# A change to a kernel

A Trainium2 kernel in raw Bass. Each change is traced through the code before it is run; then its result is given, and at the end why.

## The inputs

From the reference program:

~~~python
kernel_name = 'mk_flamingo_gated_d2_seqx_r4_41f237'
~~~

The reference program's inputs, by name, type and shape:

~~~text
x: float32 [2, 1024, 256]
ctx_1024: float32 [2, 77, 256]
fside_BxSxS2_0: float32 [2, 1024, 77]
g_xattn: float32 [2]
g_ffn: float32 [2]
L0_xattn_w_q: float32 [256, 256]
L0_xattn_w_k: float32 [256, 256]
L0_xattn_w_v: float32 [256, 256]
L0_xattn_w_o: float32 [256, 256]
L0_ffn_w1: float32 [1024, 256]
L0_ffn_w2: float32 [256, 1024]
L1_xattn_Wq: float32 [256, 256]
L1_xattn_bq: float32 [256]
L1_xattn_Wk: float32 [256, 256]
L1_xattn_bk: float32 [256]
L1_xattn_Wv: float32 [256, 256]
L1_xattn_bv: float32 [256]
L1_xattn_Wo: float32 [256, 256]
L1_xattn_bo: float32 [256]
L1_xattn_distance_scaling: float32 []
L1_ffn_router_w: float32 [8, 256]
L1_ffn_router_b: float32 [8]
L1_ffn_w1: float32 [8, 256, 1024]
L1_ffn_b1: float32 [8, 1024]
L1_ffn_w2: float32 [8, 1024, 256]
L1_ffn_b2: float32 [8, 256]
L1_ffn_gamma: float32 [256]
L1_ffn_beta: float32 [256]
~~~

## The kernel

This version passes the check below. Parts that the changes do not touch are left out, as marked.

~~~python
import numpy as np
from contextlib import ExitStack
import concourse.bass as bass
from concourse import mybir
F32, F16 = mybir.dt.float32, mybir.dt.float16
ALU = mybir.AluOpType
ACT = mybir.ActivationFunctionType
AX = mybir.AxisListType
B, S, D, H, KEYS, HID = 2, 1024, 256, 16, 77, 1024
HD = D // H
N = B * S
NT = N // 128
UR = 256
NU = N // UR
UPB = NU // B
DK = D // 128
FK = HID // 128
HH = H // 2
TPH = 5
KR = -(-HH * KEYS // TPH)
KC = KR * TPH
VW = HD + 1
VH0 = [t * KR // KEYS for t in range(TPH)]
VHN = [min(HH, ((t + 1) * KR - 1) // KEYS + 1) - VH0[t] for t in range(TPH)]
SLOTS = max(VHN)
M0 = 128 - 2 * H
SX = 16.0
SW = 16.0
SY = SX * SW
SK = 16.0
SSC = SY * SK / HD ** -0.5
SM = 1024.0
SV = 64.0
SONE = SV / SX
SHIFT = 8.0
MAGIC = 1.5 * 2.0 ** 23
EPS = 1e-5
def build(nc, io):
    es = ExitStack()
    with es:
        def sb(name, shape, dt=F32):
            return es.enter_context(nc.sbuf_tensor(name, shape, dt))
        def sem(name):
            return es.enter_context(nc.semaphore(name))
# ... lines 45 to 73 left out
        bq_c = sb("bq_c", [128, DK]); bk_c = sb("bk_c", [128, DK]); b1_c = sb("b1_c", [128, FK])
        bqs = sb("bqs", [128, DK]); bks = sb("bks", [128, DK]); b1s = sb("b1s", [128, FK])
        bv_r = sb("bv_r", [1, D])
        orow = sb("orow", [128, 2, D])
        NSC = 5
# ... lines 79 to 107 left out
        oT = [sb(f"oT_{p}", [128, 2, DK, UR], F16) for p in ("hi", "lo")]
        xn = sb("xn", [128, 2, 2, D]); xnk = tw_raw[:, :, :].rearrange("p a (t d) -> p (a t) d", d=D)
        xq = sb("xq", [128, 2, 2, D], F16)
        st = sb("st", [128, 4, 2, 6]); mv = sb("mv", [128, 4, 2, 2]); lns = sb("lns", [128, 4, 6, 2])
# ... lines 112 to 114 left out
        ham = sb("ham", [128, 4, 2]); dq2 = sb("dq2", [128, NT])
        hqT = wspace[:, 1].rearrange("p a b c -> p (a b c)").bitcast(F16).rearrange("p (a j c r) -> p a j c r", a=2, j=2, c=FK)
        eh32 = h32[:, :, :].rearrange("p a (b c r) -> p (a b) c r", b=2, c=2)
        ehT = [t[:, 0:2 * FK * UR].rearrange("p (a c r) -> p a c r", a=2, c=FK) for t in pp]
        y32, xgb = [hq1[:, i, :].rearrange("p (a j d) -> p a j d", a=2, j=2) for i in (0, 1)]
        def psum(name, banks):
            return es.enter_context(nc.psum_tensor(name, [128, banks, 512], F32))
        psD2, psBE, psR, psS = psum("psD", 2), psum("psBE", 2), psum("psR", 2), psum("psS", 2)
        psD = [psD2[:, i, :] for i in range(2)]
        psQ, psG = psR[:, 0, :], psS[:, 0, :]
        psT = [psS[:, 1, :], psR[:, 1, :]]
        def hps(n):
            return (psD2, psR)[n % 2][:, :, :].rearrange("p b c -> p (b c)")
        def hTps(j):
            return (psT[0], psBE[:, 0, :])[j][:, :].bitcast(F16)[:, 0:FK * 128].rearrange("p (c r) -> p c r", c=FK)
        def xT_bank(u):
            return psBE[:, 1, :] if u < NU - 3 else psT[0]
        def eps_(n):
            return (psD2[:, 0, :], psD2[:, 1, :], psQ, psT[1])[n % 4]
        d_x = [sem(f"d_x{u}") for u in range(NU)]
        d_ctx = sem("d_ctx"); d_row = sem("d_row"); d_col = sem("d_col")
        d_w = {k: sem(f"d_w{k[1]}{k[0]}") for k in wraw}
        d_tw1 = sem("d_tw1"); d_tw2 = sem("d_tw2"); d_ew1 = sem("d_ew1"); d_ew2 = sem("d_ew2")
        d_dist = sem("d_dist")
        d_out = [sem(f"d_out{i}") for i in (0, 1)]
        s_const = sem("s_const")
# ... lines 141 to 150 left out
        class Stage:
            def __init__(self, tag, names):
                self.s = {n: sem(f"{n}_{tag}") for n in names.split()}
            def __getitem__(self, n):
                return self.s[n]
        A = [Stage(f"a{l}", "pq pm pmT psc ppv poT pwo pxT qhi qlo mx ms mTc exp phi plo norm oTh oTl res app xn q1 xTh xTl")
             for l in (0, 1)]
        F = Stage("f0", "pm1 phT pm2 pxT gelu amax q1 hq hTc res xn xb xTh xTl")
        E = Stage("f1", "pm1 pm2 relu hlo y xgb xb out")
        L0 = Stage("l0", "xn pxT xTh xTl")
        C_ONES, C_ID, C_HMASK, C_SEL, C_VM, C_MIND, C_ID16, C_IDM = range(1, 9)
        def ge(eng, s, n):
            if n > 0:
                eng.wait_ge(s, n)
        def parts(tile, u):
            return [t[:, :, u * UR:(u + 1) * UR] for t in tile]
        block = es.enter_context(nc.Block())
        @block.sync
# ... lines 169 to 196 left out
        def _(pool):
            def link(i):
                n_pool[0] += 1
                i.then_inc(c_pool, 1)
                pool.wait_ge(c_pool, n_pool[0])
            def diag(t, v):
                link(nc.gpsimd.memset(t[:, :], 0.0))
                nc.gpsimd.affine_select(out=t[:, :], in_=t[:, :], compare_op=ALU.not_equal, fill=v, base=0,
                                        pattern=[[-1, 128]], channel_multiplier=1).then_inc(s_const, 1)
            def keys_low(l):
                pool.wait_ge(s_ks, l + 1)
                for c in range(DK):
                    for b in range(B):
                        i = nc.gpsimd.tensor_tensor(
                            kt[l][1][:, c, b, 0:HH * KEYS].rearrange("p (h k) -> p h k", h=HH),
                            ksp[1][:, c:c + 1, b * KEYS:(b + 1) * KEYS].to_broadcast([128, HH, KEYS]),
                            hmask[:, :].unsqueeze(2).to_broadcast([128, HH, KEYS]), ALU.mult)
                i.then_inc(s_ktl, 1)
            def rsqrt(n):
                pool.wait_ge(s_var, n + 1)
                nc.gpsimd.tensor_tensor(lns[:, n % 4, 1, :], lns[:, n % 4, 0, :], mhalf[:, :], ALU.pow).then_inc(s_rs, 1)
            nc.gpsimd.memset(epsc[:, 1:2], 1e-9)
            nc.gpsimd.memset(epsc[:, 3:4], MAGIC)
            def normalise(n, out, u, scale):
                rsqrt(n)
                g = lns[:, n % 4, :, :]
                pool.wait_ge(s_rs, n + 1)
                link(nc.gpsimd.tensor_tensor(g[:, 2, :], g[:, 1, :], g[:, 1, :], ALU.mult))
                link(nc.gpsimd.tensor_tensor(g[:, 3, :], g[:, 0, :], g[:, 2, :], ALU.mult))
                link(nc.gpsimd.tensor_scalar(g[:, 4, :], g[:, 3, :], -0.5 * scale, 1.5 * scale, ALU.mult, ALU.add))
                link(nc.gpsimd.tensor_tensor(g[:, 5, :], g[:, 4, :], g[:, 1, :], ALU.mult))
                link(nc.gpsimd.tensor_tensor(out, xs[:, 2 * u:2 * u + 2, :],
                                             mv[:, n % 4, :, 0:1].to_broadcast([128, 2, D]), ALU.subtract))
                return nc.gpsimd.tensor_tensor(out, out, g[:, 5, :].unsqueeze(2).to_broadcast([128, 2, D]), ALU.mult)
# ... lines 231 to 259 left out
            for u in (2, 3):
                pool.wait_ge(L0["pxT"], u - 1)
                normalise(u, xn[:, u % 2, :, :], u, SX).then_inc(L0["xn"], 1)
            keys_low(0)
            selv = selm[0:KEYS, 1, 0:HH * KEYS].rearrange("p (h k) -> p h k", h=HH)
# ... lines 265 to 277 left out
            def plo_unit(l, u):
                a = A[l]
                for r in range(5):
                    n = 5 * u + r
                    pool.wait_ge(a["phi"], n + 1)
                    ge(pool, a["ppv"], 2 * (u - 1))
                    nc.gpsimd.tensor_tensor(pl[:, u % 2, 2 * r:2 * r + 2, :], p32[:, n % 4, :, :],
                                            ph[:, u % 2, 2 * r:2 * r + 2, :], ALU.subtract).then_inc(a["plo"], 1)
            for s in range(NU + 3):
                if 1 <= s < 3:
                    for u in (2 * s + 2, 2 * s + 3):
                        pool.wait_ge(L0["pxT"], u - 1)
                        normalise(u, xn[:, u % 2, :, :], u, SX).then_inc(L0["xn"], 1)
                if 0 <= s - 1 < NU:
                    plo_unit(0, s - 1)
                u = s - 3
                if 0 <= u < NU:
                    if u == 0:
                        pool.wait_ge(L0["pxT"], NU)
                    ge(pool, A[0]["xn"], 2 * u - 2)
                    normalise(NU + u, xn[:, u % 2, :, :], u, 1.0).then_inc(A[0]["app"], 1)
            pool.wait_ge(s_gsc, 3)
            for u in range(NU):
                if u == 0:
                    pool.wait_ge(A[0]["xn"], 2 * NU)
                if u == 3:
                    pool.wait_ge(A[0]["psc"], 5 * NU)
                    keys_low(1)
                ge(pool, F["pxT"], u - 1)
                normalise(2 * NU + u, xn[:, u % 2, :, :], u, SX).then_inc(F["xn"], 1)
                nc.gpsimd.tensor_tensor(xs[:, 2 * u:2 * u + 2, :], xs[:, 2 * u:2 * u + 2, :],
                                        orow[:, 0:1, :].to_broadcast([128, 2, D]), ALU.add).then_inc(F["xb"], 1)
            pool.wait_ge(s_tw, 8)
            for s in range(NU + 3):
# ... lines 312 to 314 left out
                if 0 <= u < NU:
                    normalise(3 * NU + u, xnk[:, 2 * u:2 * u + 2, :], u, SX).then_inc(A[1]["xn"], 1)
            for u in range(NU):
                pool.wait_ge(A[1]["res"], u + 1)
# ... lines 319 to 321 left out
                i.then_inc(E["xgb"], 1)
                pool.wait_ge(A[1]["pxT"], u + 1)
                nc.gpsimd.tensor_tensor(xnk[:, 2 * u:2 * u + 2, :], xnk[:, 2 * u:2 * u + 2, :],
                                        orow[:, 1:2, :].to_broadcast([128, 2, D]), ALU.add).then_inc(E["xb"], 1)
                rsqrt(4 * NU + u)
        @block.scalar
        def _(act):
# ... lines 329 to 336 left out
            def tables_kv(l):
                act.wait_ge(s_kp, l + 1)
                ge(act, s_ks, l)
                for c in range(DK):
                    src = psQ[:, c * 256:c * 256 + B * KEYS]
                    if l == 0:
                        i = a_(k32[:, c, :], src, ACT.Copy, scale=SK)
                    else:
                        i = a_(k32[:, c, :], src, ACT.Identity, scale=SK, bias=bks[:, c:c + 1])
                i.then_inc(s_k32, 1)
                act.wait_ge(s_vp, l + 1)
                ge(act, s_v, l)
                a_(v32[:, :, :], psT[1][0:KEYS, :].rearrange("p (b d) -> p b d", b=B), ACT.Copy, scale=SV).then_inc(s_v32, 1)
            def xT_hi(stage, u, bank=psT[1]):
                act.wait_ge(stage["pxT"], u + 1)
                a_(xT[0][:, :, u * UR:(u + 1) * UR], bank[:, :].rearrange("p (c r) -> p c r", c=DK),
                   ACT.Copy).then_inc(stage["xTh"], 1)
            act.wait_ge(s_const, C_ONES)
            a_(epsc[:, 0:1], epsc[:, 1:2], ACT.Copy)
# ... lines 356 to 392 left out
            def expert_weights(s, r):
                raw, w, d = ((ew1_raw, ew1, d_ew1), (ew2_raw, ew2, d_ew2))[s - 2]
                if r == 1:
                    act.wait_ge(d, 16)
                n = w[0].shape[1] // 2
                i = r // 3
                a_(w[0][:, i * n:(i + 1) * n, :], raw[:, i * n:(i + 1) * n, :], ACT.Copy, scale=SW).then_inc(s_sph, 1)
            def attn_slot(l, s):
                a = A[l]
                u = s - 1
                if 0 <= u < NU:
                    act.wait_ge(a["pmT"], u + 1)
                    ge(act, a["psc"], 5 * (u - 1))
                    o = mT[M0:, u % 2, :] if l == 0 else bmT[M0:, u * UR:(u + 1) * UR]
                    a_(o, psT[1][0:2 * H, 0:UR // 2].bitcast(F16), ACT.Copy).then_inc(a["mTc"], 1)
                u = s
                if u < NU:
                    act.wait_ge(a["pq"], u + 1)
                    ge(act, a["psc"], 5 * (u - 1))
                    for c in range(DK):
                        if l == 0:
                            i = a_(q[0][:, u % 2, c, :], psQ[:, c * UR:(c + 1) * UR], ACT.Copy)
                        else:
                            i = a_(q[0][:, u % 2, c, :], psQ[:, c * UR:(c + 1) * UR], ACT.Identity, bias=bqs[:, c:c + 1])
                    i.then_inc(a["qhi"], 1)
                for r in range(6):
                    if l == 0:
                        setup(s, r)
                    if l == 1 and s in (2, 3) and r in (1, 4):
                        expert_weights(s, r)
                    u = s - 1
                    n = 5 * u + r
                    if r < 5 and 0 <= u < NU:
                        act.wait_ge(a["psc"], n + 1)
                        ge(act, a["plo"], n - 3)
                        a_(p32[:, n % 4, :, :], psD[n % 2][0:KR, :].rearrange("p (t r) -> p t r", t=2),
                           ACT.Exp, scale=1.0 / SSC).then_inc(a["exp"], 1)
                    if r > 0 and 0 <= u < NU:
                        n -= 1
                        act.wait_ge(a["exp"], n + 1)
                        ge(act, a["ppv"], 2 * (u - 1))
                        a_(ph[:, u % 2, 2 * r - 2:2 * r, :], p32[:, n % 4, :, :], ACT.Copy).then_inc(a["phi"], 1)
                    u = s - 3
                    if r == 2 and 0 <= u < NU:
                        act.wait_ge(a["poT"], u + 1)
                        ge(act, a["pwo"], u - 1)
                        a_(oT[0][:, u % 2, :, :], psT[0][:, :].rearrange("p (c r) -> p c r", c=DK),
                           ACT.Copy).then_inc(a["oTh"], 1)
                    u = s - 5
                    if r == 1 and l == 0 and 0 <= u < NU:
                        act.wait_ge(a["xn"], 2 * u + 1)
                        for j in (0, 1):
                            i = a_(xn[:, u % 2, j, :], xn[:, u % 2, j, :], ACT.Identity, scale=am[:, 2, j:j + 1],
                                   bias=epsc[:, 3:4])
                        i.then_inc(a["q1"], 1)
                u = s - 5
                if 0 <= u < NU:
                    if l == 0:
                        act.wait_ge(a["pxT"], u + 1)
                        a_(xT[0][:, :, u * UR:(u + 1) * UR],
                           psT[0][:, 0:256].bitcast(F16).rearrange("p (c r) -> p c r", c=DK),
                           ACT.Copy).then_inc(a["xTh"], 1)
                    else:
                        xT_hi(a, u, psT[0])
            def ternary_first(s):
                f = F
                if s == 0:
                    act.wait_ge(s_bias, 2)
                u = s
                if u < NU:
                    for j in (0, 1):
                        n = 2 * u + j
                        act.wait_ge(f["pm1"], n + 1)
                        if u > 0:
                            act.wait_ge(f["amax"], u)
                            act.wait_ge(f["q1"], 2 * u)
                        a_(h32[:, j, :], hps(n), ACT.Gelu, scale=dq1[:, n:n + 1]).then_inc(f["gelu"], 1)
                u = s - 1
                if 0 <= u < NU:
                    for j in (0, 1):
                        act.wait_ge(f["phT"], 2 * u + j + 1)
                        ge(act, f["pm2"], u - 1)
                        a_(hqT[:, u % 2, j, :, :], hTps(j), ACT.Copy).then_inc(f["hTc"], 1)
            def ternary_second(s):
                f = F
                u = s
                if u < NU:
                    for j in (0, 1):
                        n = 2 * u + j
                        act.wait_ge(f["amax"], u + 1)
                        ge(act, f["hq"], n - 1)
                        a_(hq1[:, j, :], h32[:, j, :], ACT.Identity, scale=ham[:, 2, j:j + 1], bias=epsc[:, 3:4]).then_inc(f["q1"], 1)
                u = s - 4
                if 0 <= u < NU:
                    xT_hi(f, u, xT_bank(u))
            def ternary_slot(s):
                ternary_first(s)
                ternary_second(s)
            def expert_hidden(u):
                e = E
                if u == 0:
                    act.wait_ge(s_spl, 8)
                for r in range(4):
                    n = 4 * u + r
# ... lines 497 to 503 left out
            def expert_out(u):
                pass
            for s in range(NU + 1):
                attn_slot(0, s)
                if s < 3:
                    xT_hi(L0, 2 * s + 3, psT[0])
                if s == 0:
                    act.wait_ge(d_dist, 32)
                    a_(distN[:, :, :], distN[:, :, :], ACT.Ln, bias=epsc[:, 1:2]).then_inc(s_ln, 1)
                    a_(distT[:, :], distT[:, :], ACT.Ln, bias=epsc[0:KEYS, 1:2]).then_inc(s_ln, 1)
                if s == NU:
                    tables_kv(1)
            for s in range(4):
                ternary_first(s)
                attn_slot(0, NU + 1 + s)
                ternary_second(s)
            for s in range(4, NU + 1):
                ternary_slot(s)
            attn_slot(1, 0)
            ternary_slot(NU + 1)
            attn_slot(1, 1)
            ternary_slot(NU + 2)
            attn_slot(1, 2)
# ... lines 527 to 543 left out
        def _(dve):
            v = nc.vector
            def link(i):
                n_dve[0] += 1
                i.then_inc(c_dve, 1)
                dve.wait_ge(c_dve, n_dve[0])
            def stats(n, src, eps=EPS):
                for j in (0, 1):
                    i = v.bn_stats(st[:, n % 4, j, :], src[:, j, :])
                link(i)
                for j in (0, 1):
                    i = v.bn_aggr(mv[:, n % 4, j, :], st[:, n % 4, j, :])
                link(i)
                v.tensor_scalar(lns[:, n % 4, 0, :], mv[:, n % 4, :, 1], eps, None, ALU.add).then_inc(s_var, 1)
            def refine(n, scale):
                g = lns[:, n % 4, :, :]
                dve.wait_ge(s_rs, n + 1)
                link(v.tensor_tensor(g[:, 2, :], g[:, 1, :], g[:, 1, :], ALU.mult))
                link(v.tensor_tensor(g[:, 3, :], g[:, 0, :], g[:, 2, :], ALU.mult))
                link(v.tensor_scalar(g[:, 4, :], g[:, 3, :], -0.5 * scale, 1.5 * scale, ALU.mult, ALU.add))
                link(v.tensor_tensor(g[:, 5, :], g[:, 4, :], g[:, 1, :], ALU.mult))
                return g[:, 5, :]
            def apply(n, out, src, r):
                for j in (0, 1):
                    i = v.tensor_scalar(out[:, j, :], src[:, j, :], mv[:, n % 4, j, 0:1], r[:, j:j + 1],
                                        ALU.subtract, ALU.mult)
                return i
            def xT_lo(stage, u, bank=psT[1]):
                dve.wait_ge(stage["xTh"], u + 1)
                v.tensor_tensor(xT[1][:, :, u * UR:(u + 1) * UR], bank[:, :].rearrange("p (c r) -> p c r", c=DK),
                                xT[0][:, :, u * UR:(u + 1) * UR], ALU.subtract).then_inc(stage["xTl"], 1)
            def split_keys(l):
                dve.wait_ge(s_k32, l + 1)
                ge(dve, s_ktl, l)
                link(v.tensor_copy(ksp[0][:, :, :], k32[:, :, :]))
                v.tensor_tensor(ksp[1][:, :, :], k32[:, :, :], ksp[0][:, :, :], ALU.subtract).then_inc(s_ks, 1)
            def keys_high(l, i):
                c, b = divmod(i, B)
                if l == 1 and i == 0:
                    dve.wait_ge(A[0]["psc"], 5 * NU)
                v.tensor_tensor(kt[l][0][:, c, b, 0:HH * KEYS].rearrange("p (h k) -> p h k", h=HH),
                                ksp[0][:, c:c + 1, b * KEYS:(b + 1) * KEYS].to_broadcast([128, HH, KEYS]),
                                hmask[:, :].unsqueeze(2).to_broadcast([128, HH, KEYS]), ALU.mult).then_inc(s_kt, 1)
# ... lines 587 to 601 left out
            def ln0_stats(u):
                dve.wait_ge(d_x[u], 16)
                stats(u, xs[:, 2 * u:2 * u + 2, :])
            def ln0_apply(u, r):
                ge(dve, L0["pxT"], u - 1)
                apply(u, xn[:, u % 2, :, :], xs[:, 2 * u:2 * u + 2, :], r).then_inc(L0["xn"], 1)
            def split_low(k, raw, hl):
                dve.wait_ge(s_sph, k)
                v.scalar_tensor_tensor(hl[1][:, :, :], raw[:, :, :], SW, hl[0][:, :, :],
                                       ALU.mult, ALU.subtract).then_inc(s_spl, 1)
# ... lines 612 to 625 left out
            def ln0_steps(s, r):
                u = 2 * s + 2 + r // 3
                if r % 3 == 2 and u + 2 < NU:
                    ln0_stats(u + 2)
                if r == (3 if s == 0 else 5):
                    xT_lo(L0, 2 * s + 2, psT[0])
# ... lines 632 to 649 left out
            def ternary_scales():
                dve.wait_ge(s_wsp, 1)
                link(v.tensor_scalar(ws[:, :], psG[:, 0:2], 1.0 / (D * HID), EPS, ALU.mult, ALU.max))
                v.tensor_scalar(ws127[:, :], ws[:, :], 1.0 / 127.0, None, ALU.mult)
                v.reciprocal(wrs[:, :], ws[:, :]).then_inc(s_ws, 1)
            def ternary_round(k, i):
                raw, w = [t[:, :, :].rearrange("p c n -> p (c n)")[:, i * 512:(i + 1) * 512]
                          for t in ((tw1_raw, tw1), (tw2_raw, tw2))[k]]
                dve.wait_ge(s_tr, 4 * k + i + 1)
                link(v.tensor_scalar(raw, raw, MAGIC, 1.0, ALU.subtract, ALU.min))
                v.tensor_scalar(w, raw, -1.0, None, ALU.max).then_inc(s_tw, 1)
            def bias_low(i):
                c = slice(i * N // 2, (i + 1) * N // 2)
                dve.wait_ge(s_bt, i + 1)
                v.scalar_tensor_tensor(bT[1][:, c], distT[:, c], dcol[0:KEYS, 0:1], bT[0][:, c], ALU.mult,
                                       ALU.subtract).then_inc(s_bias, 1)
            def expert_weights_low(k, i):
                raw, w = ((ew1_raw, ew1), (ew2_raw, ew2))[k]
                c = slice(i * w[0].shape[1] // 2, (i + 1) * w[0].shape[1] // 2)
                dve.wait_ge(s_sph, 4 + 2 * k + i + 1)
                v.scalar_tensor_tensor(w[1][:, c, :], raw[:, c, :], SW, w[0][:, c, :], ALU.mult,
                                       ALU.subtract).then_inc(s_spl, 1)
            def quantise(l, u, step):
                a = A[l]
                if step == 0:
                    dve.wait_ge(a["app"], u + 1)
                    link(v.tensor_reduce(am[:, 0, :], xn[:, u % 2, :, :], AX.X, ALU.max, apply_absolute_value=True))
                    link(v.tensor_scalar(am[:, 1, :], am[:, 0, :], EPS, None, ALU.max))
                    link(v.reciprocal(am[:, 3, :], am[:, 1, :]))
                    ge(dve, a["q1"], u)
                    v.tensor_scalar(dq1[:, 2 * u:2 * u + 2], am[:, 1, :], ws127[:, 0:1], None, ALU.mult)
                    v.tensor_scalar(am[:, 2, :], am[:, 3, :], 127.0, None, ALU.mult).then_inc(a["xn"], 1)
                else:
                    dve.wait_ge(a["q1"], u + 1)
                    ge(dve, a["pxT"], u - 1)
                    v.tensor_scalar(xq[:, u % 2, :, :], xn[:, u % 2, :, :], MAGIC, None, ALU.subtract).then_inc(a["xn"], 1)
            def later_stages(l, s):
                if l == 0 and 4 <= s < 8:
                    for i in (0, 1):
                        ternary_round(*divmod(2 * (s - 4) + i, 4))
                if l == 0 and s in (5, 6):
                    split_low(s - 2, wraw[1, "qo"[s - 5]], whl[1, "qo"[s - 5]])
                if l == 0 and s in (6, 7):
                    bias_low(s - 6)
                if l == 1 and 3 <= s < 7:
                    expert_weights_low(*divmod(s - 3, 2))
            def attn_slot(l, s, guess0):
                a = A[l]
                u = s
                if u < NU:
                    dve.wait_ge(a["qhi"], u + 1)
                    for c in range(DK):
                        if l == 0:
                            i = v.tensor_tensor(q[1][:, u % 2, c, :], psQ[:, c * UR:(c + 1) * UR], q[0][:, u % 2, c, :], ALU.subtract)
                        else:
                            i = v.scalar_tensor_tensor(q[1][:, u % 2, c, :], psQ[:, c * UR:(c + 1) * UR], bqs[:, c:c + 1],
                                                       q[0][:, u % 2, c, :], ALU.add, ALU.subtract)
                    i.then_inc(a["qlo"], 1)
                for r in range(6):
                    j, k = divmod(r, 3)
                    if s < NU:
                        n = 6 * s + r
                        hn = (6, 6, 4)[k]
                        dve.wait_ge(a["pm"], n + 1)
                        v.tensor_reduce(mx[:, s % 2, j, 6 * k:6 * k + hn],
                                        psBE[:, n % 2, 0:hn * KEYS].rearrange("p (h k) -> p h k", h=hn),
                                        AX.X, ALU.max).then_inc(a["mx"], 1)
                    u = s - 3
                    if r == 2 and 0 <= u < NU:
                        dve.wait_ge(a["oTh"], u + 1)
                        v.tensor_tensor(oT[1][:, u % 2, :, :], psT[0][:, :].rearrange("p (c r) -> p c r", c=DK),
                                        oT[0][:, u % 2, :, :], ALU.subtract).then_inc(a["oTl"], 1)
                    if l == 0 and s < 3:
                        ln0_steps(s, r)
                    if l == 0 and r == 3 and 0 <= s - 5 < NU:
                        quantise(l, s - 5, 1)
                    if l == 0 and s == 1 and r in (0, 2, 5):
                        small_columns(r)
                    if s == 1 and 1 <= r < 5:
                        if l == 0 and r == 1:
                            dve.wait_ge(s_const, C_VM)
                        tables_v(l, r)
# ... lines 732 to 752 left out
                if 0 <= u < NU:
                    for j in (0, 1):
                        dve.wait_ge(a["ppv"], 2 * u + j + 1)
                        ge(dve, a["poT"], u - 1)
                        bank = psBE[:, j, 0:H * VW].rearrange("p (h c) -> p h c", c=VW)
                        link(v.reciprocal(rec[:, j, :], bank[:, :, HD]))
                        v.tensor_tensor(o32[:, u % 2, j, :].rearrange("p (h d) -> p h d", h=H), bank[:, :, 0:HD],
                                        rec[:, j, :].unsqueeze(2).to_broadcast([128, H, HD]), ALU.mult).then_inc(a["norm"], 1)
                u = s - 5
                if l == 1 and 0 <= u < NU:
                    xT_lo(a, u, psT[0])
                later_stages(l, s)
            def ternary_first(s):
                f = F
                u = s
                if u < NU:
                    g = ham
                    for j in (0, 1):
                        n = 2 * u + j
                        dve.wait_ge(f["gelu"], n + 1)
                        i = v.tensor_reduce(g[:, 0, j:j + 1], h32[:, j, :], AX.X, ALU.max, apply_absolute_value=True)
                    link(i)
                    link(v.tensor_scalar(g[:, 1, :], g[:, 0, :], EPS, None, ALU.max))
                    link(v.reciprocal(g[:, 3, :], g[:, 1, :]))
                    ge(dve, f["q1"], 2 * u)
                    v.tensor_scalar(dq2[:, 2 * u:2 * u + 2], g[:, 1, :], ws127[:, 1:2], gate[:, 2:3], ALU.mult, ALU.mult)
                    v.tensor_scalar(g[:, 2, :], g[:, 3, :], 127.0, None, ALU.mult).then_inc(f["amax"], 1)
            def ternary_second(s):
                f = F
                u = s
                if u < NU:
                    for j in (0, 1):
                        n = 2 * u + j
                        dve.wait_ge(f["q1"], n + 1)
                        ge(dve, f["phT"], n - 3)
                        v.tensor_scalar(hq[:, u % 2, j, :], hq1[:, j, :], MAGIC, None, ALU.subtract).then_inc(f["hq"], 1)
                u = s - 2
                if 0 <= u < NU:
                    x_u = xs[:, 2 * u:2 * u + 2, :]
                    dve.wait_ge(f["pm2"], u + 1)
                    for j in (0, 1):
                        n = 2 * u + j
                        i = v.scalar_tensor_tensor(x_u[:, j, :], psG[:, j * D:(j + 1) * D], dq2[:, n:n + 1],
                                                   x_u[:, j, :], ALU.mult, ALU.add)
                    i.then_inc(f["res"], 1)
                    dve.wait_ge(f["res"], u + 1)
                    stats(2 * NU + u, x_u)
                u = s - 4
                if 0 <= u < NU:
                    xT_lo(f, u, xT_bank(u))
            def ternary_slot(s):
                ternary_first(s)
                ternary_second(s)
            def expert_hidden(u):
                e = E
                dve.wait_ge(A[1]["ppv"], min(2 * (NU - 1 + u), 2 * NU))
                for r in range(4):
                    n = 4 * u + r
                    dve.wait_ge(e["relu"], n + 1)
                    ge(dve, e["pm2"], u - 1)
                    link(v.tensor_copy(ehT[0][:, u % 2, 2 * r:2 * r + 2, :], eh32[:, n % 4, :, :]))
                    v.tensor_tensor(ehT[1][:, u % 2, 2 * r:2 * r + 2, :], eh32[:, n % 4, :, :],
                                    ehT[0][:, u % 2, 2 * r:2 * r + 2, :], ALU.subtract).then_inc(e["hlo"], 1)
# ... lines 816 to 831 left out
            for s in range(NU + 1):
                attn_slot(0, s, NU)
                if s < 3:
                    xT_lo(L0, 2 * s + 3, psT[0])
                if s == 0:
                    split_low(2, wraw[0, "o"], whl[0, "o"])
                    tables_v(0, 0)
                if s == 2:
                    ternary_scales()
            for s in range(4):
                ternary_first(s)
                attn_slot(0, NU + 1 + s, NU)
                ternary_second(s)
            for s in range(4, NU + 1):
                ternary_slot(s)
                if s == 4:
                    split_keys(1)
                if 5 <= s < 9:
                    keys_high(1, s - 5)
                if s == 7:
# ... lines 852 to 874 left out
        def _(pe):
            mm, tr = nc.tensor.matmul, nc.tensor.transpose
            def x_transposes(src, done, bank=psT[1]):
                for j in (0, 1):
                    for c in range(DK):
                        i = tr(bank[:, c * UR + j * 128:c * UR + j * 128 + 128], src[:, j, c * 128:(c + 1) * 128], id32[:, :])
                i.then_inc(done, 1)
            def tables_kv(l):
                pe.wait_ge(d_ctx, 16)
                pe.wait_ge(d_w[l, "k"], 16)
                if l == 1:
                    pe.wait_ge(A[0]["qlo"], NU)
                    pe.wait_ge(A[0]["mTc"], NU)
                for c in range(DK):
                    for k in range(DK):
                        i = mm(psQ[:, c * 256:c * 256 + B * KEYS], wraw[l, "k"][:, k, c * 128:(c + 1) * 128],
                               ctxT[:, k, :], start=(c == 0 and k == 0), stop=(c == k == DK - 1))
                i.then_inc(s_kp, 1)
                pe.wait_ge(d_w[l, "v"], 16)
                if l == 1:
                    pe.wait_ge(d_col, 16 * 4)
                for b in range(B):
                    o = psT[1][0:KEYS, b * D:(b + 1) * D]
                    for k in range(DK):
                        i = mm(o, ctxT[:, k, b * KEYS:(b + 1) * KEYS], wraw[l, "v"][:, k, :],
                               start=(b == 0 and k == 0), stop=(b == 1 and k == DK - 1 and l == 0))
                    if l == 1:
                        i = mm(o, ones32[0:1, 0:KEYS], bv_r[:, :], start=False, stop=(b == 1))
                i.then_inc(s_vp, 1)
            def tables_vo(l, k):
                b, hf = divmod(k, 2)
                if k == 0:
                    pe.wait_ge(s_v, l + 1)
                    if l == 1:
                        pe.wait_ge(F["res"], NU)
                else:
                    pe.wait_ge(s_vo, 8 * l + 2 * k - 1)
                for p in (0, 1):
                    for t in range(TPH):
                        h0 = hf * HH + VH0[t]
                        i = mm(psG[0:KR, p * 240 + t * 48:p * 240 + t * 48 + 48], sel[:, t * KR:(t + 1) * KR],
                               vsp[p][:, b, h0 * HD:(h0 + SLOTS) * HD], start=(p == 0 and t == 0), stop=(p == 1 and t == TPH - 1))
                i.then_inc(s_vop, 1)
            def ln0_transposes(u):
                pe.wait_ge(L0["xn"], u + 1)
                if u == 1:
                    pe.wait_ge(s_v32, 1)
                if u > 1:
                    pe.wait_ge(L0["xTh"], u)
                    pe.wait_ge(L0["xTl"], u)
                x_transposes(xn[:, u % 2, :, :], L0["pxT"], psT[1] if u == 1 else psT[0])
            tables_kv(0)
# ... lines 927 to 954 left out
            def maxima(l, u, r):
                a, b = A[l], u // UPB
                j, k = divmod(r, 3)
                n = 6 * u + r
                if r == 0:
                    pe.wait_ge(a["qhi"], u + 1)
                    if u == 0:
                        pe.wait_ge(s_kt, 4 * l + 4)
                ge(pe, a["mx"], n - 1)
                if r < 2:
                    ge(pe, a["norm"], 2 * u - 4)
                hn = (6, 6, 4)[k]
                first = True
                if l == 1:
                    mm(psBE[:, n % 2, 0:hn * KEYS], idm[:, :],
                       bN[:, 2 * u + j:2 * u + j + 1, :].to_broadcast([128, hn, KEYS]), start=True, stop=False)
                    first = False
                for hf, c0, c1, o0 in (((0, 0, 6, 0),), ((0, 6, 8, 0), (1, 0, 4, 2)), ((1, 4, 8, 0),))[k]:
                    i = mm(psBE[:, n % 2, o0 * KEYS:(o0 + c1 - c0) * KEYS], q[0][:, u % 2, hf, j * 128:(j + 1) * 128],
                           kt[l][0][:, hf, b, c0 * KEYS:c1 * KEYS], start=first, stop=(k != 1 or hf == 1))
                    first = False
                i.then_inc(a["pm"], 1)
            def values(l, u):
# ... lines 978 to 981 left out
                pe.wait_ge(a["plo"], 5 * u + 5)
                pe.wait_ge(a["mx"], min(6 * (u + 3), 6 * NU))
                for j in (0, 1):
                    rows_ = slice(j * 128, (j + 1) * 128)
                    for hf in (0, 1):
                        for t in range(TPH):
                            h0, hn = hf * HH + VH0[t], VHN[t]
                            o = psBE[:, j, h0 * VW:(h0 + hn) * VW]
                            ov = o.rearrange("p (s c) -> p s c", c=VW)
                            w, wl = vo[l][:, b, hf, t, 0:hn, :], vlo[l][:, b, hf, t, 0:hn, :]
# ... lines 992 to 1013 left out
            def queries(l, u):
                a = A[l]
                ge(pe, a["qhi"], u)
                ge(pe, a["qlo"], u)
                xh, xl = parts(xT, u)
                w = whl[l, "q"]
                for c in range(DK):
                    for k in range(DK):
                        for x_, w_ in ((xh, 0), (xl, 0), (xh, 1)):
                            i = mm(psQ[:, c * UR:(c + 1) * UR], w[w_][:, k, c * 128:(c + 1) * 128], x_[:, k, :],
                                   start=(c == 0 and k == 0 and x_ is xh and w_ == 0), stop=(c == k == DK - 1 and w_ == 1))
                i.then_inc(a["pq"], 1)
            def input_transposed(l, u):
                a, s = A[l], u + 5
                if not 0 <= u < NU:
                    return
                ge(pe, a["oTh"], min(s - 2, NU))
                ge(pe, a["oTl"], min(s - 2, NU))
                pe.wait_ge(a["xn"], (2 if l == 0 else 1) * (u + 1))
                ge(pe, a["xTh"], u)
                if l == 1:
                    ge(pe, a["xTl"], u)
                if l == 0:
                    ge(pe, F["hTc"], 2 * (s - NU - 1) - 1)
                    for j in (0, 1):
                        for c in range(DK):
                            i = tr(psT[0][:, (c * UR + j * 128) // 2:(c * UR + j * 128) // 2 + 64].bitcast(F16),
                                   xq[:, u % 2, j, c * 128:(c + 1) * 128], id16[:, :])
                    i.then_inc(a["pxT"], 1)
                else:
                    x_transposes(xnk[:, 2 * u:2 * u + 2, :], a["pxT"], psT[0])
            def outputs_transposed(l, u):
                a = A[l]
                if not 0 <= u < NU:
                    return
                if u == 0:
                    pe.wait_ge((L0, F)[l]["xTl"], NU)
                pe.wait_ge(a["norm"], 2 * u + 2)
                if l == 0:
                    ge(pe, F["hTc"], 2 * (u - NU + 2) - 1)
                ge(pe, a["xTh"], u - 2)
                if l == 1:
                    ge(pe, a["xTl"], u - 2)
                ge(pe, a["oTh"], u)
                ge(pe, a["oTl"], u)
                for j in (0, 1):
                    for c in range(DK):
                        i = tr(psT[0][:, c * UR + j * 128:c * UR + j * 128 + 128],
                               o32[:, u % 2, j, c * 128:(c + 1) * 128], id32[:, :])
                i.then_inc(a["poT"], 1)
            def attn_slot(l, s):
                    a = A[l]
                    u = s - 1
                    if 0 <= u < NU:
                        pe.wait_ge(a["ms"], u + 1)
                        ge(pe, a["mTc"], u)
                        if l == 0 and u == 0:
                            pe.wait_ge(s_const, C_ID16)
                            pe.wait_ge(L0["xTl"], 2)
                        for j in (0, 1):
                            i = tr(psT[1][0:2 * H, j * 64:(j + 1) * 64].bitcast(F16), mhl[:, u % 2, j, :], id16[:, :])
                        i.then_inc(a["pmT"], 1)
                    if s < NU:
                        before(l, s)
                        queries(l, s)
                    for r in range(6):
                        if r < 5 and 0 <= s - 1 < NU:
                            scores(l, s - 1, r)
                        if s < NU:
                            maxima(l, s, r)
                        if r == 1:
                            outputs_transposed(l, s - 3)
                        if s == 1 and 1 <= r < 5:
                            tables_vo(l, r - 1)
                        if l == 0 and s < 3 and r == (1 if s == 0 else 3):
                            ln0_transposes(2 * s + 2)
                    if 0 <= s - 3 < NU:
                        if s == 3 and l == 0:
                            pe.wait_ge(s_spl, 2)
                            pe.wait_ge(s_ws, 1)
                        project(l, s - 3)
                    input_transposed(l, s - 5)
                    if 0 <= s - 2 < NU:
                        values(l, s - 2)
                    if l == 0 and s < 3:
                        ln0_transposes(2 * s + 3)
            def before(l, u):
                pe.wait_ge((L0, F)[l]["xTl"], u + 1)
                if u == 0:
                    pe.wait_ge(s_spl, (1, 4)[l])
                    if l == 0:
                        pe.wait_ge(s_k32, 1)
                    if l == 1:
                        pe.wait_ge(s_const, C_IDM)
                        pe.wait_ge(s_bias, 2)
                        pe.wait_ge(F["hTc"], 2 * NU)
                        pe.wait_ge(F["xTl"], NU - 3)
                        pe.wait_ge(F["gelu"], 2 * NU)
                if u == 2 and l == 0:
                    pe.wait_ge(s_abs, 2)
                    pe.wait_ge(s_vo, 8)
                    mm(psG[:, 0:2], ones32[:, :], wsum[:, :], start=True, stop=True).then_inc(s_wsp, 1)
            def ternary_first(s):
                f = F
                if s == 0:
                    pe.wait_ge(s_tw, 8)
                    pe.wait_ge(A[0]["exp"], 5 * NU)
                    pe.wait_ge(A[0]["mTc"], NU)
                    pe.wait_ge(s_k32, 2)
                    pe.wait_ge(s_v32, 2)
                if s == 1:
                    pe.wait_ge(A[0]["norm"], 2 * NU)
                if s == 2:
                    pe.wait_ge(A[0]["res"], NU)
                u = s
                if u < NU:
                    for j in (0, 1):
                        n = 2 * u + j
                        pe.wait_ge(A[0]["xTh"], u + 1)
                        ge(pe, f["gelu"], n - 1)
                        for c in (0, 1):
                            for k in range(DK):
                                i = mm(hps(n)[:, c * 512:(c + 1) * 512], xT[0][:, k, n * 128:(n + 1) * 128],
                                       tw1[:, k, c * 512:(c + 1) * 512], start=(k == 0), stop=(k == DK - 1))
                        i.then_inc(f["pm1"], 1)
                u = s - 1
                if 0 <= u < NU:
                    for j in (0, 1):
                        n = 2 * u + j
                        pe.wait_ge(f["hq"], n + 1)
                        pe.wait_ge(A[0]["xTh"], min(u + 5, NU))
                        ge(pe, f["hTc"], 2 * u - 1 + j)
                        for c in range(FK):
                            i = tr(hTps(j)[:, c, :], hq[:, u % 2, j, c * 128:(c + 1) * 128], id16[:, :])
                        i.then_inc(f["phT"], 1)
            def ternary_second(s):
                f = F
                u = s - 2
                if 0 <= u < NU:
                    pe.wait_ge(f["hTc"], 2 * u + 2)
                    ge(pe, f["res"], u)
                    for j in (0, 1):
                        for c in range(FK):
                            i = mm(psG[:, j * D:(j + 1) * D], hqT[:, u % 2, j, c, :], tw2[:, c, :],
                                   start=(j == 0 and c == 0), stop=(j == 1 and c == FK - 1))
                    i.then_inc(f["pm2"], 1)
                u = s - 4
                if 0 <= u < NU:
                    pe.wait_ge(f["xn"], u + 1)
                    if u == NU - 3:
                        pe.wait_ge(f["hTc"], 2 * NU)
                    ge(pe, f["xTh"], u)
                    ge(pe, f["xTl"], u)
                    x_transposes(xn[:, u % 2, :, :], f["pxT"], xT_bank(u))
            def ternary_slot(s):
                ternary_first(s)
                ternary_second(s)
            def expert_hidden(u):
                e = E
                if u == 0:
                    pe.wait_ge(s_spl, 8)
                    pe.wait_ge(A[1]["qlo"], NU)
                    pe.wait_ge(A[1]["mTc"], NU)
                pe.wait_ge(A[1]["xTl"], u + 1)
                xh, xl = parts(xT, u)
                for r in range(4):
# ... lines 1180 to 1191 left out
            def expert_out(u):
# ... lines 1193 to 1197 left out
                for j in (0, 1):
                    o = psG[:, j * D:(j + 1) * D]
                    for c in range(FK):
                        for x_, w_ in ((0, 0), (0, 1), (1, 0)):
                            i = mm(o, ehT[x_][:, u % 2, c, j * 128:(j + 1) * 128], ew2[w_][:, c, :],
                                   start=(j == 0 and c == 0 and x_ == 0 and w_ == 0),
                                   stop=(j == 1 and c == FK - 1 and x_ == 1))
                i.then_inc(e["pm2"], 1)
            for s in range(NU + 1):
                attn_slot(0, s)
                if s == NU:
                    tables_kv(1)
            for s in range(4):
                ternary_first(s)
                attn_slot(0, NU + 1 + s)
                ternary_second(s)
            for s in range(4, NU + 1):
                ternary_slot(s)
            attn_slot(1, 0)
            ternary_slot(NU + 1)
            attn_slot(1, 1)
            ternary_slot(NU + 2)
            attn_slot(1, 2)
# ... lines 1221 to 1236 left out
_OUT = ((B, S, D), "float32")
def kernel(**inputs):
# ... lines 1239 to 1241 left out
    arrays = {
# ... lines 1243 to 1253 left out
        "bv": a["L1_xattn_bv"].reshape(1, D), "bo": a["L1_xattn_bo"].reshape(1, D),
        "b1": a["L1_ffn_b1"][0].reshape(FK, 128).T, "b2": a["L1_ffn_b2"][0:1],
        "gamma": a["L1_ffn_gamma"].reshape(1, D), "beta": a["L1_ffn_beta"].reshape(1, D),
    }
    arrays = {k: np.ascontiguousarray(v) for k, v in arrays.items()}
    nc = bacc.Bacc("TRN2", target_bir_lowering=False, num_devices=1)
    io = {k: nc.dram_tensor(f"in_{k}", v.shape, mybir.dt.from_np(v.dtype), kind="ExternalInput").ap()
          for k, v in arrays.items()}
    io["out"] = nc.dram_tensor("out_0", (N, D), F32, kind="ExternalOutput").ap()
# ... lines 1263 to 1266 left out
~~~

## The check

Each version is built for the chip and then run in the instruction-level simulator with its race detector on. The run must end, and the outputs must be finite and agree with the reference within bounds. A version can fail by a data race, a semaphore race, a deadlock, NaN or inf, wrong values, a read of memory that it has not written, or a refusal by the build. The simulator fills memory that was never written with NaN and refuses most reads of bytes that still belong to an earlier tile.

## Change 1, to the kernel above

~~~diff
--- before.py
+++ after.py
@@ -126,9 +126,7 @@
         def hps(n):
             return (psD2, psR)[n % 2][:, :, :].rearrange("p b c -> p (b c)")
         def hTps(j):
-            return (psT[0], psBE[:, 0, :])[j][:, :].bitcast(F16)[:, 0:FK * 128].rearrange("p (c r) -> p c r", c=FK)
-        def xT_bank(u):
-            return psBE[:, 1, :] if u < NU - 3 else psT[0]
+            return psBE[:, j, :][:, :].bitcast(F16)[:, 0:FK * 128].rearrange("p (c r) -> p c r", c=FK)
         def eps_(n):
             return (psD2[:, 0, :], psD2[:, 1, :], psQ, psT[1])[n % 4]
         d_x = [sem(f"d_x{u}") for u in range(NU)]
@@ -438,6 +436,8 @@
                         ge(act, a["pwo"], u - 1)
                         a_(oT[0][:, u % 2, :, :], psT[0][:, :].rearrange("p (c r) -> p c r", c=DK),
                            ACT.Copy).then_inc(a["oTh"], 1)
+                    if r == 2 and l == 0 and s > NU:
+                        ternary_first(s - NU - 1)
                     u = s - 5
                     if r == 1 and l == 0 and 0 <= u < NU:
                         act.wait_ge(a["xn"], 2 * u + 1)
@@ -484,7 +484,7 @@
                         a_(hq1[:, j, :], h32[:, j, :], ACT.Identity, scale=ham[:, 2, j:j + 1], bias=epsc[:, 3:4]).then_inc(f["q1"], 1)
                 u = s - 4
                 if 0 <= u < NU:
-                    xT_hi(f, u, xT_bank(u))
+                    xT_hi(f, u, psT[0])
             def ternary_slot(s):
                 ternary_first(s)
                 ternary_second(s)
@@ -514,7 +514,6 @@
                 if s == NU:
                     tables_kv(1)
             for s in range(4):
-                ternary_first(s)
                 attn_slot(0, NU + 1 + s)
                 ternary_second(s)
             for s in range(4, NU + 1):
@@ -719,6 +718,8 @@
                         dve.wait_ge(a["oTh"], u + 1)
                         v.tensor_tensor(oT[1][:, u % 2, :, :], psT[0][:, :].rearrange("p (c r) -> p c r", c=DK),
                                         oT[0][:, u % 2, :, :], ALU.subtract).then_inc(a["oTl"], 1)
+                    if r == 2 and l == 0 and s > NU:
+                        ternary_first(s - NU - 1)
                     if l == 0 and s < 3:
                         ln0_steps(s, r)
                     if l == 0 and r == 3 and 0 <= s - 5 < NU:
@@ -799,7 +800,7 @@
                     stats(2 * NU + u, x_u)
                 u = s - 4
                 if 0 <= u < NU:
-                    xT_lo(f, u, xT_bank(u))
+                    xT_lo(f, u, psT[0])
             def ternary_slot(s):
                 ternary_first(s)
                 ternary_second(s)
@@ -839,7 +840,6 @@
                 if s == 2:
                     ternary_scales()
             for s in range(4):
-                ternary_first(s)
                 attn_slot(0, NU + 1 + s, NU)
                 ternary_second(s)
             for s in range(4, NU + 1):
@@ -1034,7 +1034,6 @@
                 if l == 1:
                     ge(pe, a["xTl"], u)
                 if l == 0:
-                    ge(pe, F["hTc"], 2 * (s - NU - 1) - 1)
                     for j in (0, 1):
                         for c in range(DK):
                             i = tr(psT[0][:, (c * UR + j * 128) // 2:(c * UR + j * 128) // 2 + 64].bitcast(F16),
@@ -1049,8 +1048,6 @@
                 if u == 0:
                     pe.wait_ge((L0, F)[l]["xTl"], NU)
                 pe.wait_ge(a["norm"], 2 * u + 2)
-                if l == 0:
-                    ge(pe, F["hTc"], 2 * (u - NU + 2) - 1)
                 ge(pe, a["xTh"], u - 2)
                 if l == 1:
                     ge(pe, a["xTl"], u - 2)
@@ -1083,6 +1080,8 @@
                             maxima(l, s, r)
                         if r == 1:
                             outputs_transposed(l, s - 3)
+                    if r == 2 and l == 0 and s > NU:
+                        ternary_first(s - NU - 1)
                         if s == 1 and 1 <= r < 5:
                             tables_vo(l, r - 1)
                         if l == 0 and s < 3 and r == (1 if s == 0 else 3):
@@ -1107,7 +1106,6 @@
                         pe.wait_ge(s_const, C_IDM)
                         pe.wait_ge(s_bias, 2)
                         pe.wait_ge(F["hTc"], 2 * NU)
-                        pe.wait_ge(F["xTl"], NU - 3)
                         pe.wait_ge(F["gelu"], 2 * NU)
                 if u == 2 and l == 0:
                     pe.wait_ge(s_abs, 2)
@@ -1141,7 +1139,6 @@
                     for j in (0, 1):
                         n = 2 * u + j
                         pe.wait_ge(f["hq"], n + 1)
-                        pe.wait_ge(A[0]["xTh"], min(u + 5, NU))
                         ge(pe, f["hTc"], 2 * u - 1 + j)
                         for c in range(FK):
                             i = tr(hTps(j)[:, c, :], hq[:, u % 2, j, c * 128:(c + 1) * 128], id16[:, :])
@@ -1160,11 +1157,11 @@
                 u = s - 4
                 if 0 <= u < NU:
                     pe.wait_ge(f["xn"], u + 1)
-                    if u == NU - 3:
-                        pe.wait_ge(f["hTc"], 2 * NU)
+                    if u == 0:
+                        pe.wait_ge(A[0]["xTh"], NU)
                     ge(pe, f["xTh"], u)
                     ge(pe, f["xTl"], u)
-                    x_transposes(xn[:, u % 2, :, :], f["pxT"], xT_bank(u))
+                    x_transposes(xn[:, u % 2, :, :], f["pxT"], psT[0])
             def ternary_slot(s):
                 ternary_first(s)
                 ternary_second(s)
@@ -1208,7 +1205,6 @@
                 if s == NU:
                     tables_kv(1)
             for s in range(4):
-                ternary_first(s)
                 attn_slot(0, NU + 1 + s)
                 ternary_second(s)
             for s in range(4, NU + 1):
~~~

### Trace

1. The diff, hunk by hunk.
- `hTps(j)`: the F16 hidden-transpose target moves from (psT[0], psBE bank 0) to psBE banks 0 and 1. `xT_bank` is deleted.
- ACT `attn_slot`: at r == 2, l == 0, s > NU, `ternary_first(s - NU - 1)` is called. ACT `ternary_second` uses psT[0]. The ACT main loop drops its own `ternary_first(s)`.
- DVE: the same three edits.
- PE `input_transposed` and `outputs_transposed`: two waits on F["hTc"] are removed.
- PE `attn_slot`: an `if r == 2 and l == 0 and s > NU:` line and a `ternary_first` call are inserted between `outputs_transposed` and `tables_vo`.
- PE `before`: the wait on F["xTl"] for NU - 3 is removed.
- PE `ternary_first`: the wait on A[0]["xTh"] is removed.
- PE `ternary_second`: the u == NU-3 wait on hTc is replaced by a u == 0 wait on A[0]["xTh"] for NU, and the bank becomes psT[0].
- PE main loop: `ternary_first(s)` is removed.

2. Names. Does any use of `xT_bank` survive? The printed uses are ACT and DVE `ternary_second` and PE's `x_transposes(...)`, and all three are rewritten to psT[0]. `ternary_first` is defined after `attn_slot` on each engine, but the name is looked up when `attn_slot` is called from the loops below both definitions. No name error appears in printed lines.

3. ACT and DVE placement. In ACT, `for r in range(6):` stands at 16 spaces and the new `if r == 2 ...` at 20, inside the loop body. For s = 9 (NU = 2048/256 = 8) it calls `ternary_first(0)`, for s = 12 `ternary_first(3)`. DVE has the same shape: loop at 16, new `if` at 20. Both engines emit the four units once each, and `range(4, NU + 1)` covers the rest. That placement is consistent.

4. PE placement. PE's `attn_slot` has a deeper body: `a = A[l]` at 20 spaces and `for r in range(6):` also at 20. The loop body is at 24: `if r < 5 and 0 <= s - 1 < NU:`, `if s < NU:`, `if r == 1:`. The inserted line is `if r == 2 and l == 0 and s > NU:` at 20 spaces. Does it sit inside the loop? No: 20 is the indentation of the `for` itself, so the loop ends just before it. Python accepts this, since the inserted body `ternary_first(s - NU - 1)` is at 24.

5. What falls under the new `if`? The two following statements, unchanged at 24 spaces, are
 `if s == 1 and 1 <= r < 5: tables_vo(l, r - 1)` and
 `if l == 0 and s < 3 and r == (1 if s == 0 else 3): ln0_transposes(2 * s + 2)`.
They now belong to the body of the new `if`. After the loop r is 5, so `r == 2` is false for every s. Nothing in that body is ever emitted: no `ternary_first(0..3)`, no `tables_vo`, no `ln0_transposes(2)`, `(4)`, `(6)` on PE. The next line, `if 0 <= s - 3 < NU:`, is at 20 and runs as before.

6. Slot 0 on PE by hand (l = 0, s = 0). `before(0, 0)` waits on L0["xTl"] >= 1, then `queries(0, 0)`, then maxima r = 0..5. In the passing code `ln0_transposes(2)` ran at r = 1 and gave L0["pxT"] its third increment. Now the slot goes on to `if l == 0 and s < 3: ln0_transposes(2 * s + 3)`, that is u = 3.

7. What does `ln0_transposes(3)` need? `pe.wait_ge(L0["xn"], 4)`, then `pe.wait_ge(L0["xTh"], 3)` and `pe.wait_ge(L0["xTl"], 3)`. L0["xTh"] is raised only by ACT's `xT_hi`, each call first doing `act.wait_ge(stage["pxT"], u + 1)`. L0["pxT"] is raised only by `x_transposes` inside `ln0_transposes`.

8. How high can L0["pxT"] be then? Could an unseen call before slot 0 supply unit 2? Units 0 and 1 precede slot 0, in left-out lines after `tables_kv(0)`. Pool's `for u in (2, 3)` normalises unit 2 after pxT >= 1 and unit 3 after pxT >= 2, so xn can reach 4. Unit 2 was transposed by the removed call `ln0_transposes(2 * s + 2)` with s = 0; a second one before it would have repeated the unit in the passing code and overrun the six remaining units 2..7. So pxT stops at 2.

9. The third xTh increment belongs to u = 2 and waits for pxT >= 3. ACT's call for it is in left-out `setup`, but the counterpart is visible on DVE: `ln0_steps(0, 3)` runs `xT_lo(L0, 2, psT[0])`, which waits for xTh >= 3. The next ACT call printed, `xT_hi(L0, 3, psT[0])`, waits for pxT >= 4. Every route to xTh = 3 needs a PE transpose PE cannot issue, because PE is itself held at the xTh >= 3 wait (or earlier). The circle is PE on xTh, ACT on pxT, PE. DVE stands on xTh too.

10. Can PE be stopped, or a different fault met, before that? Maxima r = 5 waits for mx >= 4; DVE issues its fourth reduction at r = 3 before `ln0_steps`, so PE passes. Scores and values are absent in slot 0. Up to here PSUM and SBUF accesses are the old ones less one transpose, with no new bank use; psBE is used by maxima only. The new hTps targets and removed waits matter from slot NU+2 = 10, which is never reached.

11. Remaining places, briefly. The missing `tables_vo` calls in slot 1 would leave s_vop unraised, and `before(0, 2)` waits for s_vo >= 8. The missing PE `ternary_first(0)` would leave F["pm1"] at 0 while ACT waits on `f["pm1"], n + 1` = 1. Both are further permanent waits behind the first. For the bank move, psT[0] is handed over by `A[0]["xTh"], NU` at u == 0; it is never executed.

12. Forecast. The stop at slot 0 is independent of timing: it rests on calls that are never emitted, so it holds on every schedule. Possible races in the later ternary slots come after it. The kernel is expected to hang, with PE waiting for L0["xTh"] >= 3 and ACT for a third L0["pxT"].

Verdict before the run: it deadlocks (chance of passing: 2 in 100).

### Result

The version deadlocked.

~~~text
DeadlockException: Deadlock detected!
simulate(): machine quiescent with 29 timeline(s) still parked — deadlock:
  core 0 I-2045: parked on SemWait { wait: SyncWait { sync_type: semaphore, id: 229, ant_name: Some("xTh_l0"), wait_mode: sem_ge_imm, wait_value: Some(3), wait_reg: None }, receive_overhead_ns: 7 }
  core 0 I-212: parked on SemWait { wait: SyncWait { sync_type: semaphore, id: 228, ant_name: Some("pxT_l0"), wait_mode: sem_ge_imm, wait_value: Some(3), wait_reg: None }, receive_overhead_ns: 8 }
  core 0 I-3690: parked on SemWait { wait: SyncWait { sync_type: semaphore, id: 229, ant_name: Some("xTh_l0"), wait_mode: sem_ge_imm, wait_value: Some(3), wait_reg: None }, receive_overhead_ns: 12 }
[cut]
~~~

## Trying a fix

Steps 4 to 9 found it: PE's inserted `if` ends the loop, so `ln0_transposes(2)` is never emitted. The message agrees, with waits on `xTh_l0` and `pxT_l0` for 3; its list is cut. Moving the two inserted lines into the loop restores every call.

~~~diff
--- before.py
+++ after.py
@@ -1081,6 +1081,6 @@
                         if r == 1:
                             outputs_transposed(l, s - 3)
-                    if r == 2 and l == 0 and s > NU:
-                        ternary_first(s - NU - 1)
+                        if r == 2 and l == 0 and s > NU:
+                            ternary_first(s - NU - 1)
                         if s == 1 and 1 <= r < 5:
                             tables_vo(l, r - 1)
~~~

PE again issues the transposes and `tables_vo`, and its `ternary_first` stands at r == 2 as on ACT and DVE. The psBE banks are freed by norm >= 16 before the first hidden transpose, and psT[0] by A[0]["xTh"] >= 8. The main risk is a wait cycle in slots 9 to 12: the place of DVE's `quantise` step 0 is left out, and ACT needs it at r == 1. It likely precedes `ternary_first`, so a pass is expected. Chance of passing: 86 in 100.

The patched version passed the check.

The pass confirms that the nesting was the fault and cures it: the calls are emitted again, with no wait added and no part of the change given up. The forecast's wait cycle rested on left-out lines and did not appear in the simulator; the patched version was not run on a chip. The bank move and each removed wait passed together with the rest, so none is proven alone.

## Why change 1 failed

The rule comes from the code: Python nesting decides which instructions exist, and a statement that leaves a loop sees only the last value of the loop variable. Before the change, the `tables_vo` and `ln0_transposes(2 * s + 2)` statements stood inside PE's `for r in range(6):` and ran at their own r. A chip would hang too, since the first emitted transposes that would give the third increment of L0["pxT"], those of `ln0_transposes(3)`, stand behind PE's own wait for L0["xTh"] >= 3; not run.

The trace in hindsight. The forecast was right. Steps 4 and 5 decided it by comparing the indentation of the inserted line with the `for` line and finding r equal to 5 afterwards. Steps 6 to 9 then gave the exact values, 3 and 3, that the message prints. Step 8 inferred from left-out lines that units 0 and 1 precede slot 0, and step 9 placed ACT's unit 2 copy in `setup`. The parked wait on `pxT_l0` agrees with a count that stops at 2, but the message names no engine, and it may be Pool's wait before it normalises unit 4, which the trace did not list; so it does not show ACT's copy or the place of its call. The later stops in step 11 come from the same indentation, and the patched version has neither. The bank move and the removed waits, left open in steps 10 to 12, passed the check in the patched version.

To carry over. When a call is inserted into a Python loop that emits instructions, compare its indentation with the loop line on each engine separately, and check which existing statements below it change their parent.
